# Reordering of the start-up sequence on the Activation, Vector and Tensor queues of a LIF block: first timestep, membrane loads, recurrent weight split and placement of the first pair's statistics

A Trainium2 kernel in raw Bass, reviewed for correctness before it was run.

## The reference

~~~python
import numpy as np
import jax
import jax.numpy as jnp
def _softmax(x, axis=-1):
    return jax.nn.softmax(x, axis=axis)
def _gelu(x):
    return jax.nn.gelu(x, approximate=True)
def _silu(x):
    return jax.nn.silu(x)
def _sigmoid(x):
    return jax.nn.sigmoid(x)
def _layernorm(x, axis=-1, eps=1e-5):
    m = jnp.mean(x, axis=axis, keepdims=True)
    v = jnp.var(x, axis=axis, keepdims=True)
    return (x - m) / jnp.sqrt(v + eps)
def _scatter_add(tgt, idx, src, axis=0):
    return tgt.at[idx].add(src)
def _segment_sum(src, seg, n):
    return jax.ops.segment_sum(src, seg, n)
kernel_name = 'mk_conv_preact_d1_conv_nchw8_9882b9'
def setup_inputs(seed: int = 0):
    np.random.seed(seed)
    _w = jnp.asarray
    def _rec_inputs():
        import jax
        import jax.numpy as jnp
        _gk = jax.random.key(seed)
        x = -0.000125 + 0.9999 * jax.random.normal(jax.random.fold_in(_gk, 1), (32, 8, 256, 512), jnp.float32)
        return x
    x = _rec_inputs()
    def _L0_conv_setup():
        import jax, jax.numpy as jnp
        import numpy as np
        T, B, N, D = (32, 8, 256, 512)
        TAU = 2.0
        VTH = 1.0
        ALPHA = 4.0
        def _spike(v):
            s = jax.nn.sigmoid(ALPHA * v)
            return s + jax.lax.stop_gradient((v > 0).astype(v.dtype) - s)
        key = jax.random.key(seed)
        k0, k1, k2 = jax.random.split(key, 3)
        scale = 1.0 / np.sqrt(D)
        return {'x': jax.random.normal(k0, (T, B, N, D), jnp.float32), 'tr_mx': jnp.zeros((B, N, D), jnp.float32), 'W_lif': jax.random.normal(k1, (D, D), jnp.float32) * scale, 'b_lif': jnp.zeros((D,), jnp.float32), 'W_rec': jax.random.normal(k2, (D, D), jnp.float32) * scale, 'b_rec': jnp.zeros((D,), jnp.float32)}
    _L0_conv_all = _L0_conv_setup()
    _L0_conv_in = {k: v for k, v in _L0_conv_all.items() if k in ('tr_mx', 'W_lif', 'b_lif', 'W_rec', 'b_rec', )}
    del _L0_conv_all
    return {
        "x": x,
        "L0_conv_tr_mx": _L0_conv_in["tr_mx"],
        "L0_conv_W_lif": _L0_conv_in["W_lif"],
        "L0_conv_b_lif": _L0_conv_in["b_lif"],
        "L0_conv_W_rec": _L0_conv_in["W_rec"],
        "L0_conv_b_rec": _L0_conv_in["b_rec"],
    }
def reference(x, L0_conv_tr_mx, L0_conv_W_lif, L0_conv_b_lif, L0_conv_W_rec, L0_conv_b_rec):
    import jax
    import jax.numpy as jnp
    def _L0_conv_ref(x, tr_mx, W_lif, b_lif, W_rec, b_rec):
        import jax, jax.numpy as jnp
        import numpy as np
        T, B, N, D = (32, 8, 256, 512)
        TAU = 2.0
        VTH = 1.0
        ALPHA = 4.0
        def _spike(v):
            s = jax.nn.sigmoid(ALPHA * v)
            return s + jax.lax.stop_gradient((v > 0).astype(v.dtype) - s)
        inp = jnp.einsum('tbnd,de->tbne', x, W_lif) + b_lif
        def step(mem, i_t):
            mem = mem + (i_t - mem) / TAU
            sp = _spike(mem - VTH)
            mem = mem * (1.0 - sp)
            return (mem, sp)
        _, sp_seq = jax.lax.scan(step, tr_mx, inp)
        g = x * (1.0 - sp_seq)
        rec_x = jnp.einsum('tbnd,dp->tbnp', g, W_rec) + b_rec
        return rec_x
    def _gn(v, G=4, eps=1e-5):
        B_, C_, H_, W_ = v.shape
        g = v.reshape(B_, G, C_ // G, H_, W_)
        m = jnp.mean(g, axis=(2, 3, 4), keepdims=True)
        s = jnp.var(g, axis=(2, 3, 4), keepdims=True)
        return ((g - m) / jnp.sqrt(s + eps)).reshape(v.shape)
    def _ln_c(v, eps=1e-6):
        m = jnp.mean(v, axis=1, keepdims=True)
        s = jnp.var(v, axis=1, keepdims=True)
        return (v - m) / jnp.sqrt(s + eps)
    def _ln_t(v, eps=1e-5):
        m = jnp.mean(v, axis=-1, keepdims=True)
        s = jnp.var(v, axis=-1, keepdims=True)
        return (v - m) / jnp.sqrt(s + eps)
    def _to_tokens(v):
        B_, C_, H_, W_ = v.shape
        return v.reshape(B_, C_, H_ * W_).transpose(0, 2, 1)
    def _from_tokens(t, like):
        B_, C_, H_, W_ = like.shape
        return t.transpose(0, 2, 1).reshape(B_, C_, H_, W_)
    x = x + _L0_conv_ref(_gn(x), L0_conv_tr_mx, L0_conv_W_lif, L0_conv_b_lif, L0_conv_W_rec, L0_conv_b_rec)
    return x
_drawn_inputs = setup_inputs
def setup_inputs(seed=0):
    import zlib
    import numpy as np
    out = dict(_drawn_inputs(seed))
    spreads = {'L0_conv_tr_mx': (0.0, 0.587), 'L0_conv_b_lif': (0.0, 0.1), 'L0_conv_b_rec': (0.0, 0.1)}
    factors = {}
    for name, (base, spread) in spreads.items():
        noise = np.random.default_rng([zlib.crc32(name.encode()), seed]).standard_normal(out[name].shape)
        drawn = base * np.exp(spread * noise) if base else spread * noise
        out[name] = jnp.asarray(drawn.astype(out[name].dtype))
    for name, factor in factors.items():
        out[name] = (out[name] * factor).astype(out[name].dtype)
    return out
~~~

## The kernel before

This version passed the check below.

~~~python
from contextlib import ExitStack
import concourse.bass as bass
from concourse import mybir
P = 128
QUAD = 32
BANK = 512
def lif_block(nc: bass.Bass, x, tr_mx, w_lif, b_lif, w_rec, b_rec, out):
    f32 = mybir.dt.float32
    f32r = mybir.dt.float32r
    bf16 = mybir.dt.bfloat16
    ALU = mybir.AluOpType
    ACT = mybir.ActivationFunctionType
    T, B, N, D = x.shape
    GROUPS = 4
    R = B // GROUPS * N
    TPP = R // P
    C = D // P
    Q = P // QUAD
    M = R // QUAD
    S = T * GROUPS
    EPS = 1e-5
    SLOTS = 4
    AHEAD_BLK = 4
    AHEAD_NAT = 2
    BLK_INC = 16 * Q
    assert R == BANK and D == BANK and TPP == C == Q == GROUPS == SLOTS == 4
    x_rows = x.rearrange("t b n d -> (t b n) d")
    x_blk = x_rows.rearrange("(s m i) (q f) -> s q i m f", m=M, i=QUAD, q=Q)
    x_nat = x_rows.rearrange("(s j p) d -> s p j d", p=P, j=TPP)
    out_nat = out.rearrange("t b n d -> (t b n) d").rearrange("(s j p) d -> s p j d", p=P, j=TPP)
    mem_blk = tr_mx.rearrange("b n d -> (b n) d").rearrange("(g m i) (q f) -> g q i m f", m=M, i=QUAD, q=Q)
    w_lif_rows = w_lif.rearrange("(q c i) e -> q i c e", q=Q, i=QUAD)
    w_rec_rows = w_rec.rearrange("(q c i) e -> q i c e", q=Q, i=QUAD)
    b_lif_rows = b_lif.rearrange("(q c i) -> q i c", q=Q, i=QUAD)
    with ExitStack() as ctx:
        def sb(name, shape, dt=f32):
            return ctx.enter_context(nc.sbuf_tensor(name, shape, dt))
        def pb(name):
            return ctx.enter_context(nc.psum_tensor(name, [P, BANK], f32))
        def sem(name):
            return ctx.enter_context(nc.semaphore(name))
        blk_ring = [sb(f"blk_ring{i}", [P, M, P]) for i in range(SLOTS)]
        nat_ring = [sb(f"nat_ring{i}", [P, TPP, D]) for i in range(SLOTS)]
        unused = sb("unused", [P, M * P], bf16)
        xT = [sb(f"xT{i}", [P, 2, C, R], f32r) for i in range(2)]
        gated = [sb(f"gated{i}", [P, 2, C, R], f32r) for i in range(2)]
        state = [sb(f"state{g}", [P, C, R]) for g in range(GROUPS)]
        u_buf = [sb(f"u{i}", [P, R]) for i in range(2)]
        wl = sb("wl", [P, 2, C, D], f32r)
        wr = sb("wr", [P, 2, C, D], f32r)
        b_rec_bc = sb("b_rec_bc", [P, D])
        b_lif_col = sb("b_lif_col", [P, C])
        averaging = sb("averaging", [P, P])
        minus_half = sb("minus_half", [P, 2])
        sums = sb("sums", [P, 2])
        squares = sb("squares", [P, 2])
        neg_mean = sb("neg_mean", [P, 2])
        var_eps = sb("var_eps", [P, 2])
        rstd = sb("rstd", [P, 2])
        shift = sb("shift", [P, 2])
        raw_w_lif, raw_w_rec = state[3], state[2]
        TB = 3
        xT_ps = [pb(f"xT_ps{i}") for i in range(TB)]
        y_ps = [pb(f"y_ps{i}") for i in range(2)]
        r_ps = [pb(f"r_ps{i}") for i in range(2)]
        stat_ps = pb("stat_ps")
        blk_loaded = [sem(f"blk_loaded{i}") for i in range(SLOTS)]
        nat_loaded = [sem(f"nat_loaded{i}") for i in range(SLOTS)]
        out_stored = [sem(f"out_stored{i}") for i in range(SLOTS)]
        w_lif_loaded = sem("w_lif_loaded")
        w_rec_loaded = sem("w_rec_loaded")
        b_lif_loaded = sem("b_lif_loaded")
        b_rec_loaded = sem("b_rec_loaded")
        mem_loaded = [sem(f"mem_loaded{g}") for g in range(GROUPS)]
        averaging_ready = sem("averaging_ready")
        half_ready = sem("half_ready")
        wl_hi_ready = sem("wl_hi_ready")
        wl_ready = sem("wl_ready")
        wr_hi_ready = sem("wr_hi_ready")
        wr_ready = sem("wr_ready")
        mem_transposed = sem("mem_transposed")
        sum_ready = sem("sum_ready")
        mean_ready = sem("mean_ready")
        neg_mean_ready = sem("neg_mean_ready")
        var_ready = sem("var_ready")
        var_eps_ready = sem("var_eps_ready")
        rstd_ready = sem("rstd_ready")
        shift_ready = sem("shift_ready")
        squares_ready = sem("squares_ready")
        xn_ready = sem("xn_ready")
        chunk_transposed = sem("chunk_transposed")
        hi_ready = sem("hi_ready")
        lo_ready = sem("lo_ready")
        y_ready = sem("y_ready")
        u_ready = sem("u_ready")
        gated_ready = sem("gated_ready")
        reset_done = sem("reset_done")
        state_ready = sem("state_ready")
        residual_ready = sem("residual_ready")
        r_ready = sem("r_ready")
        out_ready = sem("out_ready")
        block = ctx.enter_context(nc.Block())
        LOOP_FIRST = 4
        LOOPS = (S - AHEAD_BLK - LOOP_FIRST) // SLOTS
        LOOP_END = LOOPS * SLOTS
        LAST_Q = S - LOOP_END
        def has(b, q, d):
            return not isinstance(b, int) or 0 <= b + q + d < S
        def starts_pair(b, q):
            return q % 2 == 0 and has(b, q, 2)
        def dma_count(b, q, inc=16):
            return b * (inc // SLOTS) + inc * (q // SLOTS + 1)
        @block.sync
        def _(sp):
            def load_blk(b, q):
                for h in range(Q):
                    sp.dma_start(blk_ring[q % SLOTS][h * QUAD:(h + 1) * QUAD],
                                 x_blk[b + q, h]).then_inc(blk_loaded[q % SLOTS], 16)
            def load_nat(b, q):
                sp.dma_start(nat_ring[q % SLOTS][:], x_nat[b + q]).then_inc(nat_loaded[q % SLOTS], 16)
            def step(b, q):
                if has(b, q, AHEAD_BLK):
                    sp.wait_ge(chunk_transposed, (b + q) * C + C)
                    load_blk(b, q + AHEAD_BLK)
                if has(b, q, AHEAD_NAT):
                    if has(b, q, AHEAD_NAT - SLOTS):
                        sp.wait_ge(out_stored[(q + AHEAD_NAT) % SLOTS], dma_count(b, q + AHEAD_NAT - SLOTS))
                    else:
                        sp.wait_ge(mem_transposed, (b + q + AHEAD_NAT + 1) * C)
                    load_nat(b, q + AHEAD_NAT)
                if has(b, q, -1):
                    sp.wait_ge(out_ready, (b + q) * TPP)
                    sp.dma_start(out_nat[b + q - 1], nat_ring[(q - 1) % SLOTS][:]).then_inc(out_stored[(q - 1) % SLOTS], 16)
            load_blk(0, 0)
            for h in range(Q):
                sp.dma_start(raw_w_lif[h * QUAD:(h + 1) * QUAD], w_lif_rows[h]).then_inc(w_lif_loaded, 16)
            load_blk(0, 1)
            for h in range(Q):
                sp.dma_start(b_lif_col[h * QUAD:(h + 1) * QUAD], b_lif_rows[h],
                             allow_slow_non_contiguous=True).then_inc(b_lif_loaded, 16)
            for g in range(GROUPS):
                for h in range(Q):
                    sp.dma_start(nat_ring[g][h * QUAD:(h + 1) * QUAD].rearrange("p j d -> p (j d)").rearrange("p (m f) -> p m f", m=M),
                                 mem_blk[g, h]).then_inc(mem_loaded[g], 16)
                if g == 0:
                    sp.dma_start(b_rec_bc[:], b_rec.partition_broadcast(P)).then_inc(b_rec_loaded, 16)
                    for h in range(Q):
                        sp.dma_start(raw_w_rec[h * QUAD:(h + 1) * QUAD], w_rec_rows[h]).then_inc(w_rec_loaded, 16)
                    load_blk(0, 2)
                    load_blk(0, 3)
            for q in range(-AHEAD_NAT, 0):
                sp.wait_ge(mem_transposed, (q + AHEAD_NAT + 1) * C)
                load_nat(0, q + AHEAD_NAT)
            for q in range(LOOP_FIRST):
                step(0, q)
            with sp.Fori(0, LOOPS) as i:
                for q in range(LOOP_FIRST, LOOP_FIRST + SLOTS):
                    step(i * SLOTS, q)
            for q in range(LOOP_FIRST, LAST_Q + 1):
                step(LOOP_END, q)
            for i in range(SLOTS):
                sp.wait_ge(out_stored[i], 16 * (S // SLOTS))
        @block.gpsimd
        def _(pool):
            nc.gpsimd.memset(averaging[:], 1.0 / (R * D)).then_inc(averaging_ready, 1)
            nc.gpsimd.memset(minus_half[:], -0.5).then_inc(half_ready, 1)
            pool.wait_ge(half_ready, 1)
            def scales(b, q, n=2):
                cols = slice(q % 2, q % 2 + n)
                pool.wait_ge(var_eps_ready, b + q + n)
                nc.gpsimd.tensor_tensor(rstd[:, cols], var_eps[:, cols], minus_half[:, cols], ALU.pow).then_inc(rstd_ready, n)
                pool.wait_ge(rstd_ready, b + q + n)
                nc.gpsimd.tensor_tensor(shift[:, cols], neg_mean[:, cols], rstd[:, cols], ALU.mult).then_inc(shift_ready, n)
            def add_bias(b, q, j):
                if j == 0:
                    pool.wait_ge(nat_loaded[q % SLOTS], dma_count(b, q))
                rows = nat_ring[q % SLOTS][:, j, :]
                nc.gpsimd.tensor_tensor(rows, rows, b_rec_bc[:], ALU.add).then_inc(residual_ready, 1)
            def step(b, q):
                if has(b, q, 1):
                    add_bias(b, q + 1, 0)
                    add_bias(b, q + 1, 1)
                if starts_pair(b, q):
                    scales(b, q + 2)
                if has(b, q, 1):
                    add_bias(b, q + 1, 2)
                    add_bias(b, q + 1, 3)
            for q in range(2):
                scales(0, q, 1)
            pool.wait_ge(b_rec_loaded, 16)
            for j in range(TPP):
                add_bias(0, 0, j)
            for q in range(LOOP_FIRST):
                step(0, q)
            with pool.Fori(0, LOOPS) as i:
                for q in range(LOOP_FIRST, LOOP_FIRST + SLOTS):
                    step(i * SLOTS, q)
            for q in range(LOOP_FIRST, LAST_Q + 1):
                step(LOOP_END, q)
        @block.scalar
        def _(act):
            def hi_part(b, q, c):
                act.wait_ge(chunk_transposed, (b + q) * C + c + 1)
                nc.scalar.activation(xT[q % 2][:, 0, c, :], xT_ps[c % TB][:], ACT.Copy).then_inc(hi_ready, 1)
            def total(b, q, n=2):
                act.wait_ge(blk_loaded[q % SLOTS], dma_count(b, q, BLK_INC))
                if has(b, q, -1):
                    act.wait_ge(sum_ready if q % 2 and n == 2 else squares_ready, b + q)
                nc.scalar.activation(unused[:], blk_ring[q % SLOTS][:].rearrange("p m f -> p (m f)"), ACT.Copy,
                                     accum_out=sums[:, q % 2:q % 2 + 1]).then_inc(sum_ready, 1)
            def negate_means(b, q, n=2):
                cols = slice(q % 2, q % 2 + n)
                act.wait_ge(mean_ready, b + q + n)
                nc.scalar.activation(neg_mean[:, cols], stat_ps[:, cols], ACT.Copy, scale=-1.0).then_inc(neg_mean_ready, n)
            def deviations(b, q, n=2):
                if n == 1 or q % 2 == 0:
                    act.wait_ge(neg_mean_ready, b + q + n)
                else:
                    act.wait_ge(squares_ready, b + q)
                nc.scalar.activation(unused[:], blk_ring[q % SLOTS][:].rearrange("p m f -> p (m f)"), ACT.Square,
                                     bias=neg_mean[:, q % 2:q % 2 + 1],
                                     accum_out=squares[:, q % 2:q % 2 + 1]).then_inc(squares_ready, 1)
            def normalise(b, q, n=2):
                act.wait_ge(shift_ready, b + q + 1 if n == 1 else b + q - q % 2 + 2)
                slot = blk_ring[q % SLOTS]
                nc.scalar.activation(slot[:], slot[:], ACT.Identity, bias=shift[:, q % 2:q % 2 + 1],
                                     scale=rstd[:, q % 2:q % 2 + 1]).then_inc(xn_ready, 1)
            def halve(b, q, e):
                act.wait_ge(reset_done, (b + q) * C + e + 1)
                st = state[q % GROUPS][:, e, :]
                nc.scalar.activation(st, st, ACT.Identity, bias=b_lif_col[:, e:e + 1], scale=0.5).then_inc(state_ready, 1)
            def first_state(g):
                for e in range(C):
                    act.wait_ge(mem_transposed, g * C + e + 1)
                    st = state[g][:, e, :]
                    nc.scalar.activation(st, st, ACT.Identity, bias=b_lif_col[:, e:e + 1]).then_inc(state_ready, 1)
            def step(b, q):
                if starts_pair(b, q):
                    total(b, q + 2)
                    total(b, q + 3)
                if has(b, q, 1):
                    if has(b, q, -1):
                        act.wait_ge(gated_ready, (b + q) * C)
                    hi_part(b, q + 1, 0)
                    hi_part(b, q + 1, 1)
                if starts_pair(b, q):
                    negate_means(b, q + 2)
                    deviations(b, q + 2)
                if has(b, q, 1):
                    hi_part(b, q + 1, 2)
                    hi_part(b, q + 1, 3)
                if starts_pair(b, q):
                    deviations(b, q + 3)
                if has(b, q, -1):
                    for e in range(C):
                        halve(b, q - 1, e)
                if has(b, q, 2):
                    normalise(b, q + 2)
            total(0, 0, 1)
            negate_means(0, 0, 1)
            deviations(0, 0, 1)
            normalise(0, 0, 1)
            total(0, 1, 1)
            negate_means(0, 1, 1)
            deviations(0, 1, 1)
            for c in range(C):
                hi_part(0, 0, c)
            act.wait_ge(b_lif_loaded, 16 * Q)
            first_state(0)
            normalise(0, 1, 1)
            first_state(1)
            step(0, 0)
            first_state(2)
            first_state(3)
            for q in range(1, LOOP_FIRST):
                step(0, q)
            with act.Fori(0, LOOPS) as i:
                for q in range(LOOP_FIRST, LOOP_FIRST + SLOTS):
                    step(i * SLOTS, q)
            for q in range(LOOP_FIRST, LAST_Q + 1):
                step(LOOP_END, q)
        @block.vector
        def _(dve):
            def split_weight(raw, parts, ordered, loaded, hi_sem, both_sem, chunks=range(C)):
                dve.wait_ge(loaded, 16 * Q)
                for k in chunks:
                    hi, lo = ordered(parts[:, 0, k, :], False), ordered(parts[:, 1, k, :], False)
                    nc.vector.tensor_copy(hi, ordered(raw[:, k, :], True)).then_inc(hi_sem, 1)
                    dve.wait_ge(hi_sem, k + 1)
                    nc.vector.tensor_tensor(lo, ordered(raw[:, k, :], True), hi.bitcast(f32), ALU.subtract).then_inc(both_sem, 1)
            def by_feature_chunk(ap, raw):
                order = "p (q c i) -> p q c i" if raw else "p (c q i) -> p q c i"
                return ap.rearrange(order, q=Q, i=QUAD)
            def as_they_are(ap, raw):
                return ap
            def transpose_chunk(b, q, c):
                if c == 0:
                    dve.wait_ge(xn_ready, b + q + 1)
                if c == TB:
                    dve.wait_ge(lo_ready, (b + q) * C + 1)
                elif has(b, q, -1) and c == 0:
                    dve.wait_ge(lo_ready, (b + q) * C)
                nc.vector.transpose(xT_ps[c % TB][:], blk_ring[q % SLOTS][:, :, c * QUAD:(c + 1) * QUAD]
                                    ).then_inc(chunk_transposed, 1)
            def transpose_mem(g):
                dve.wait_ge(mem_loaded[g], 16 * Q)
                blocked = nat_ring[g][:].rearrange("p j d -> p (j d)").rearrange("p (m f) -> p m f", m=M)
                for c in range(C):
                    nc.vector.transpose(state[g][:, c, :], blocked[:, :, c * QUAD:(c + 1) * QUAD]).then_inc(mem_transposed, 1)
            def lo_part(b, q, c):
                dve.wait_ge(hi_ready, (b + q) * C + c + 1)
                nc.vector.tensor_tensor(xT[q % 2][:, 1, c, :], xT_ps[c % TB][:], xT[q % 2][:, 0, c, :].bitcast(f32),
                                        ALU.subtract).then_inc(lo_ready, 1)
            def spike(b, q, e):
                n = (b + q) * C + e + 1
                u, st = u_buf[e % 2], state[q % GROUPS][:, e, :]
                dve.wait_ge(y_ready, n)
                dve.wait_ge(state_ready, n)
                nc.vector.tensor_tensor(u[:], y_ps[e % 2][:], st, ALU.add).then_inc(u_ready, 1)
                dve.wait_ge(u_ready, n)
                nc.vector.scalar_tensor_tensor(gated[q % 2][:, :, e, :], u[:].unsqueeze(1).broadcast_to([P, 2, R]), 2.0,
                                               xT[q % 2][:, :, e, :].bitcast(f32), ALU.is_le, ALU.mult).then_inc(gated_ready, 1)
                nc.vector.scalar_tensor_tensor(st, u[:], 2.0, u[:], ALU.is_le, ALU.mult).then_inc(reset_done, 1)
            def output(b, q, j):
                dve.wait_ge(r_ready, (b + q) * TPP + j + 1)
                dve.wait_ge(residual_ready, (b + q) * TPP + j + 1)
                rows = nat_ring[q % SLOTS][:, j, :]
                nc.vector.tensor_tensor(rows, r_ps[j % 2][:], rows, ALU.add).then_inc(out_ready, 1)
            def add_eps(b, q, n=2):
                dve.wait_ge(var_ready, b + q + n)
                nc.vector.tensor_scalar(var_eps[:, q % 2:q % 2 + n], stat_ps[:, 2 + q % 2:2 + q % 2 + n], EPS, None,
                                        ALU.add).then_inc(var_eps_ready, n)
            def step(b, q):
                if has(b, q, 1):
                    transpose_chunk(b, q + 1, 0)
                    transpose_chunk(b, q + 1, 1)
                for part in range(4):
                    if has(b, q, 0):
                        spike(b, q, part)
                    if has(b, q, 1):
                        if part == 0:
                            lo_part(b, q + 1, 0)
                            transpose_chunk(b, q + 1, 2)
                            lo_part(b, q + 1, 1)
                            transpose_chunk(b, q + 1, 3)
                        if part == 1:
                            lo_part(b, q + 1, 2)
                            lo_part(b, q + 1, 3)
                    if has(b, q, -1):
                        output(b, q - 1, part)
                    if starts_pair(b, q) and part == 2:
                        add_eps(b, q + 2)
            split_weight(raw_w_lif, wl, by_feature_chunk, w_lif_loaded, wl_hi_ready, wl_ready, range(0, 2))
            add_eps(0, 0, 1)
            split_weight(raw_w_lif, wl, by_feature_chunk, w_lif_loaded, wl_hi_ready, wl_ready, range(2, C))
            for c in range(TB):
                transpose_chunk(0, 0, c)
            add_eps(0, 1, 1)
            for c in range(C):
                lo_part(0, 0, c)
                if c == 0:
                    transpose_chunk(0, 0, TB)
            transpose_mem(0)
            transpose_mem(1)
            split_weight(raw_w_rec, wr, as_they_are, w_rec_loaded, wr_hi_ready, wr_ready)
            step(0, 0)
            transpose_mem(2)
            transpose_mem(3)
            for q in range(1, LOOP_FIRST):
                step(0, q)
            with dve.Fori(0, LOOPS) as i:
                for q in range(LOOP_FIRST, LOOP_FIRST + SLOTS):
                    step(i * SLOTS, q)
            for q in range(LOOP_FIRST, LAST_Q + 1):
                step(LOOP_END, q)
        @block.tensor
        def _(pe):
            def means(b, q, n=2):
                pe.wait_ge(sum_ready, b + q + n)
                if has(b, q, -1):
                    pe.wait_ge(var_eps_ready, b + q)
                cols = slice(q % 2, q % 2 + n)
                nc.tensor.matmul(stat_ps[:, cols], averaging[:], sums[:, cols], start=True, stop=True).then_inc(mean_ready, n)
            def variances(b, q, n=2):
                pe.wait_ge(squares_ready, b + q + n)
                nc.tensor.matmul(stat_ps[:, 2 + q % 2:2 + q % 2 + n], averaging[:], squares[:, q % 2:q % 2 + n],
                                 start=True, stop=True).then_inc(var_ready, n)
            def lif_product(b, q, e):
                if has(b, q, -1) or e >= 2:
                    pe.wait_ge(u_ready, (b + q) * C + e - 1)
                hi, lo = xT[q % 2][:, 0], xT[q % 2][:, 1]
                cols = slice(e * P, (e + 1) * P)
                for k in range(C):
                    if e == 0:
                        pe.wait_ge(lo_ready, (b + q) * C + k + 1)
                    nc.tensor.matmul(y_ps[e % 2][:], wl[:, 1, k, cols], hi[:, k, :], start=k == 0, stop=False)
                    nc.tensor.matmul(y_ps[e % 2][:], wl[:, 0, k, cols], lo[:, k, :], start=False, stop=False)
                    last = nc.tensor.matmul(y_ps[e % 2][:], wl[:, 0, k, cols], hi[:, k, :], start=False, stop=k == C - 1)
                last.then_inc(y_ready, 1)
            def rec_product(b, q, j):
                if j == 0:
                    pe.wait_ge(gated_ready, (b + q) * C + C)
                if has(b, q, -1) or j >= 2:
                    pe.wait_ge(out_ready, (b + q) * TPP + j - 1)
                hi, lo = gated[q % 2][:, 0], gated[q % 2][:, 1]
                cols = slice(j * P, (j + 1) * P)
                for k in range(C):
                    nc.tensor.matmul(r_ps[j % 2][:], lo[:, k, cols], wr[:, 0, k, :], start=k == 0, stop=False)
                    nc.tensor.matmul(r_ps[j % 2][:], hi[:, k, cols], wr[:, 1, k, :], start=False, stop=False)
                    last = nc.tensor.matmul(r_ps[j % 2][:], hi[:, k, cols], wr[:, 0, k, :], start=False, stop=k == C - 1)
                last.then_inc(r_ready, 1)
            def step(b, q):
                for part in range(4):
                    if has(b, q, 0):
                        lif_product(b, q, part)
                    if has(b, q, -1):
                        rec_product(b, q - 1, part)
                    if starts_pair(b, q) and part == (0 if has(b, q, -1) else 1):
                        means(b, q + 2)
                    if starts_pair(b, q) and part == 2:
                        variances(b, q + 2)
            pe.wait_ge(averaging_ready, 1)
            for q in range(2):
                means(0, q, 1)
                variances(0, q, 1)
            pe.wait_ge(wl_ready, C)
            step(0, 0)
            pe.wait_ge(wr_ready, C)
            for q in range(1, LOOP_FIRST):
                step(0, q)
            with pe.Fori(0, LOOPS) as i:
                for q in range(LOOP_FIRST, LOOP_FIRST + SLOTS):
                    step(i * SLOTS, q)
            for q in range(LOOP_FIRST, LAST_Q + 1):
                step(LOOP_END, q)
_INS = ["x", "L0_conv_tr_mx", "L0_conv_W_lif", "L0_conv_b_lif", "L0_conv_W_rec", "L0_conv_b_rec"]
def kernel(**inputs):
    import numpy as _np
    import concourse.bacc as _bacc
    from concourse import mybir as _mybir
    from concourse.bass_utils import run_bass_kernel_spmd as _run
    nc = _bacc.Bacc("TRN2", target_bir_lowering=False, num_devices=1)
    arrays, args = {}, []
    for name in _INS:
        a = _np.ascontiguousarray(inputs[name])
        arrays[f"in_{name}_dram"] = a
        args.append(nc.dram_tensor(f"in_{name}_dram", a.shape, _mybir.dt.from_np(a.dtype), kind="ExternalInput").ap())
    out_shape = arrays["in_x_dram"].shape
    args.append(nc.dram_tensor("out_0_dram", out_shape, _mybir.dt.float32, kind="ExternalOutput").ap())
    lif_block(nc, *args)
    r = _run(nc, [arrays], core_ids=[0])
    return r.results[0]["out_0_dram"]
~~~

## The change

The change brings the first pipeline step forward. The Vector queue now runs `step(0, 0)` as soon as membrane group 0 is transposed, and the recurrent weight split and the other three membrane groups follow it. The Activation queue likewise normalises block 1 earlier and defers `first_state(1)` until after `step(0, 0)`. In that first step the mean and variance products for blocks 2 and 3 move one part later, through `means_after` and `variances_after`, so that the Tensor queue does not stall. Explicit waits on `wl_ready` and `wr_ready` protect the raw weights held in `state[3]` and `state[2]` before those buffers take membrane data.

~~~diff
--- before.py
+++ after.py
@@ -107,8 +107,12 @@
         def has(b, q, d):
             return not isinstance(b, int) or 0 <= b + q + d < S
         def starts_pair(b, q):
             return q % 2 == 0 and has(b, q, 2)
+        def means_after(b, q):
+            return 0 if has(b, q, -1) else 2
+        def variances_after(b, q):
+            return 2 if has(b, q, -1) else 3
         def dma_count(b, q, inc=16):
             return b * (inc // SLOTS) + inc * (q // SLOTS + 1)
         @block.sync
         def _(sp):
@@ -264,13 +268,13 @@
             negate_means(0, 1, 1)
             deviations(0, 1, 1)
             for c in range(C):
                 hi_part(0, 0, c)
+            normalise(0, 1, 1)
             act.wait_ge(b_lif_loaded, 16 * Q)
             first_state(0)
-            normalise(0, 1, 1)
+            step(0, 0)
             first_state(1)
-            step(0, 0)
             first_state(2)
             first_state(3)
             for q in range(1, LOOP_FIRST):
                 step(0, q)
@@ -347,9 +351,9 @@
                             lo_part(b, q + 1, 2)
                             lo_part(b, q + 1, 3)
                     if has(b, q, -1):
                         output(b, q - 1, part)
-                    if starts_pair(b, q) and part == 2:
+                    if starts_pair(b, q) and part == variances_after(b, q):
                         add_eps(b, q + 2)
             split_weight(raw_w_lif, wl, by_feature_chunk, w_lif_loaded, wl_hi_ready, wl_ready, range(0, 2))
             add_eps(0, 0, 1)
             split_weight(raw_w_lif, wl, by_feature_chunk, w_lif_loaded, wl_hi_ready, wl_ready, range(2, C))
@@ -360,11 +364,13 @@
                 lo_part(0, 0, c)
                 if c == 0:
                     transpose_chunk(0, 0, TB)
             transpose_mem(0)
+            step(0, 0)
+            split_weight(raw_w_rec, wr, as_they_are, w_rec_loaded, wr_hi_ready, wr_ready)
             transpose_mem(1)
-            split_weight(raw_w_rec, wr, as_they_are, w_rec_loaded, wr_hi_ready, wr_ready)
-            step(0, 0)
+            dve.wait_ge(wl_ready, C)
+            dve.wait_ge(wr_ready, C)
             transpose_mem(2)
             transpose_mem(3)
             for q in range(1, LOOP_FIRST):
                 step(0, q)
@@ -414,11 +420,11 @@
                     if has(b, q, 0):
                         lif_product(b, q, part)
                     if has(b, q, -1):
                         rec_product(b, q - 1, part)
-                    if starts_pair(b, q) and part == (0 if has(b, q, -1) else 1):
+                    if starts_pair(b, q) and part == means_after(b, q):
                         means(b, q + 2)
-                    if starts_pair(b, q) and part == 2:
+                    if starts_pair(b, q) and part == variances_after(b, q):
                         variances(b, q + 2)
             pe.wait_ge(averaging_ready, 1)
             for q in range(2):
                 means(0, q, 1)
~~~

## The check

The check is the build for the chip, then a run in the instruction-level simulator with its race detector on. The run must end, and the outputs must be finite and agree with the reference within bounds. The ways it can end:

A. it passes
B. a data race: two accesses to the same memory (SBUF, PSUM or DRAM) that nothing orders, a PSUM bank conflict among them
C. a semaphore race: a wait that different increments can meet, or an increment or clear that is not ordered with a wait and can change what the wait sees
D. deadlock or hang: instructions wait on each other for ever, whether the build finds the cycle, the simulator stops, or the run times out
E. NaN or inf turns up in an output or on the way
F. wrong values: finite, but they differ from the reference by more than the check allows
G. a read of memory that was never written or still holds another tile's data, or an access out of bounds
H. the build refuses the kernel: no space, an operand or instruction that the hardware rules do not allow, or a check of the builder such as low-precision accumulation
I. the chip stops the program with an error

## The review, before the run

**Scope.** With a symbolic `b`, or any block after 0, `has(b, q, -1)` is true. Then `means_after` is 0 and `variances_after` is 2, exactly the old parts. Only `step(0, 0)` and the prologue differ. Vector and Tensor call the same `variances_after`, so `add_eps` and `variances` stay matched.

**Raw weights in state[2] and state[3].** This is the clearest hazard. `transpose_mem(2)` overwrites `raw_w_rec`, which the Vector engine itself has just read. `step(0, 0)` no longer sits between them to supply an ordering wait. `dve.wait_ge(wr_ready, C)` covers it: the last of four increments comes from the last `lo` subtraction, the final reader. `dve.wait_ge(wl_ready, C)` does the same for `state[3]`. `transpose_mem(1)` runs before these waits but touches only `state[1]` and `nat_ring[1]`.

**Deadlock; the place that deserves the least trust.** `transpose_mem(1)` now follows Vector `step(0, 0)`. SP's `load_nat(0, 1)` waits for `mem_transposed` 8, so Pool's `add_bias(0, 1, 0)` stalls until then. Pool's `scales(0, 2)` is queued behind that, and Activation's `normalise(0, 2)` needs `shift_ready` 4. A cycle would need Vector `step(0, 0)` to depend on that scale, so each of its waits was traced:
- `transpose_chunk(0, 1, 0)` needs `xn_ready` 2. It comes from `normalise(0, 1, 1)`, fed by `scales(0, 1, 1)`, which Pool runs before any bias add.
- `spike(0, 0, e)` needs `state_ready` e+1 from `first_state(0)`, which needs `mem_transposed` 1 to 4.
- `lo_part(0, 1, 0)` and `lo_part(0, 1, 1)` need `hi_ready` 5 and 6. Those copies precede `negate_means(0, 2)` on Activation.
- `lo_part(0, 1, 2)` needs `hi_ready` 7, behind `negate_means`, hence `mean_ready` 4. Tensor issues `means(0, 2)` after `lif_product(0, 0, 2)`, which needs `u_ready` 1. `spike(0, 0, 0)` has already given that.
- `lif_product(0, 0, 3)` needs `u_ready` 2. `spike(0, 0, 1)` precedes `lo_part(0, 1, 2)`.
- `add_eps(0, 2)` needs `var_ready` 4, so `squares_ready` 4 from `deviations(0, 3)`. That sits before `normalise(0, 2)` on Activation.

Vector therefore finishes the step without Pool's `scales(0, 2)`, then transposes group 1, which releases SP, Pool and Activation. Groups 2 and 3 wait on nothing from Activation, so `first_state(1..3)` complete.

**Earlier `normalise(0, 1, 1)`.** It follows four `hi_part` calls. The fourth needs chunk 3, which needs `lo_ready` 1. Vector reaches that after `add_eps(0, 1, 1)`, whose variance comes from `deviations(0, 1, 1)`, issued before those copies. There is no cycle.

**Semaphore counts.** `state_ready` still runs group 0, 1, 2, 3 (16 increments) and only then `halve(0, 0, e)` from 17. `mem_transposed` still rises in group order. `mean_ready` and `var_ready` go 1, 2, 4. Each compute semaphore keeps a single producing queue.

**Statistics bank.** `means(0, 2)` waits for `var_eps_ready` 2 and `sum_ready` 4, so earlier Vector and Activation reads of `stat_ps` are done. `variances(0, 2)` waits for `squares_ready` 4, after `negate_means`. The next pair waits for `var_eps_ready` 4.

**Small columns.** `negate_means(0, 2)` overwrites `neg_mean` after `normalise(0, 1)` waited for `shift_ready` 2, so Pool's read is finished. `scales(0, 2)` overwrites `rstd` and `shift` behind `deviations(0, 3)`, later in Activation order than `normalise(0, 1)`.

**Other buffers.**
- `xT_ps`: reuse is still guarded by `lo_ready` 4 and 5.
- `xT[1]`: the first writes in `step(0, 0)` have no earlier reader.
- `u_buf`: the intervening `u_ready` waits order its reuse.
- `unused`: the `squares_ready`, `sum_ready` and `neg_mean_ready` waits order its writes.
- `wr`: Tensor still waits for `wr_ready` before `step(0, 1)`, where it is first used.
- `nat_ring`: refills are gated by `mem_transposed`, as before.

**Numerics and build.** There are no new compute instructions, shapes, dtypes or allocations. The arithmetic per element is unchanged.

Chances: A 93%, B 3%, C 0.5%, D 2%, E 0.3%, F 0.6%, G 0.3%, H 0.2%, I 0.1%.
Forecast: A

## The result

The version passed the check.

## An earlier try

An earlier version of this change failed with a data race:

~~~text
RaceCondition: Single-core race (core 0)
WRITE(state2) without proper synchronization with prior op READ(state2) which is DVE instruction #51, but this WRITE is only synchronized with DVE instructions through #50.
Prior Instruction I-952 : DVE TensorTensor wait:S[wr_hi_ready]>=4 out=[dt.float32r@wr_set+3584:[[4096, 128], [1, 512]]] in=[dt.float32@state2_set+1536:[[2048, 128], [1, 512]], dt.float32@wr_set+1536:[[4096, 128], [1, 512]]] op=AluOpType.subtract  update:S[wr_ready]++1
Current Instruction I-962 : DVE StreamTranspose out=[dt.float32@state2_set+1536:[[2048, 128], [1, 512]]] in=[dt.float32@nat_ring2_set+96:[[2048, 128], [128, 16], [1, 32]]]  update:S[mem_transposed]++1
~~~

From that version to this one:

~~~diff
--- before.py
+++ after.py
@@ -368,6 +368,8 @@
             step(0, 0)
             split_weight(raw_w_rec, wr, as_they_are, w_rec_loaded, wr_hi_ready, wr_ready)
             transpose_mem(1)
+            dve.wait_ge(wl_ready, C)
+            dve.wait_ge(wr_ready, C)
             transpose_mem(2)
             transpose_mem(3)
             for q in range(1, LOOP_FIRST):
~~~

## Which parts matter

Each of these was run through the same check:

- the change without its part at lines 268 to 272 (from `act.wait_ge(b_lif_loaded, 16 * Q)`) of the kernel before: deadlocked ("DeadlockException: Deadlock detected! / simulate(): machine quiescent with 15 timeline(s) still parked — deadlock: /   core 0 I-100: parked on SemWait { wait: SyncWait { sync_type: semaphore, id: 126, ant_name: Some("mem_transposed"), wait_mode: sem_ge_imm, wait_value: Some(8), wait_reg: None }, receive_overhead_ns: 0 }")
- the change without its part at lines 364 to 366 (from `transpose_mem(1)`) of the kernel before: passed the check

## Why

**Raw recurrent weights in `state[2]`.** `raw_w_rec` lives in `state[2]`. The last reader is the fourth subtraction in `split_weight(raw_w_rec, ...)`. `transpose_mem(2)` then writes the same bytes on the same queue. In the kernel before, `step(0, 0)` stood between them, and its `dve.wait_ge(u_ready, n)` waited on a later Vector instruction. The change moves that step ahead of the split.

The earlier try decides this place. It lacked the two waits, and the detector reported `WRITE(state2) without proper synchronization with prior op READ(state2) which is DVE instruction #51`, synchronized only through #50. The read is the subtraction at `state2_set+1536`, and the write is the transpose to that offset, chunk 3. The subtraction's own `wr_hi_ready>=4` wait covers the copy before it, which fits "through #50". Nothing covered the subtraction itself. `dve.wait_ge(wr_ready, C)` does: `wr_ready` reaches 4 only when the fourth subtraction completes.

**Raw LIF weights in `state[3]`.** `dve.wait_ge(wl_ready, C)` orders their last read before `transpose_mem(3)`. By the code, earlier waits already do this: Vector passes `u_ready` waits in `step(0, 0)` and `wr_hi_ready` waits in the second split, all on later Vector instructions. The wait therefore looks redundant. The earlier try stopped at `state2`, and leaving out this wait alone was not run.

**The Activation order.** Vector's `step(0, 0)` now comes before its `transpose_mem(1)`. In the full change, Activation has `step(0, 0)` before `first_state(1)`. The run that kept the old Activation order deadlocked:
- On Activation, `first_state(1)` stands before `step(0, 0)` and waits first for `mem_transposed` 5.
- On Vector, `lo_part(0, 1, 0)` stands in `step(0, 0)`, before `transpose_mem(1)`. It waits for `hi_ready` 5, which comes from `hi_part(0, 1, 0)` in Activation's `step(0, 0)`.
- So Activation waits for a transpose that Vector reaches only after the step, and Vector waits for a copy that Activation reaches only after `first_state(1)`.

The printed wait, `mem_transposed` 8, matches SP before `load_nat(0, 1)`. With the count at 4, Activation would stand at 5. SP is a waiter outside that two-queue cycle.

**Why the new order ends.** Activation can block at `normalise(0, 2)`, which needs `shift_ready` 4. That leads through Pool's `add_bias(0, 1, 0)` and SP's `load_nat(0, 1)` to `mem_transposed` 8. Everything Vector's `step(0, 0)` needs from Activation precedes that point: `xn_ready` 2, `state_ready` 1 to 4, `sum_ready` 4 for `means(0, 2)`, `hi_ready` 5 to 8, and `squares_ready` 4 for `variances(0, 2)`. SP issues blocks 2 and 3, the recurrent weights and all membrane loads before its first wait.

**Counts.** Moving Activation's step ahead of `first_state(1)` keeps `state_ready` in order because `halve` is guarded by `if has(b, q, -1):`, false at block 0.

**What is not settled.** The run without the part at lines 364 to 366 passed. Read as restoring the old Vector order, it shows that the new Activation order also works with the old Vector order. The earlier `normalise(0, 1, 1)` and the later statistics products were not left out by themselves. By the code neither is needed for the check, but this is not run.

## On a chip

The skill page "VectorE: DVE Perf Modes" reports measured stale data for a same-engine read-after-write with no semaphore; the hazard here is a write after a read on one engine, so nothing shown settles whether the unguarded version would go wrong on silicon. The simulator pass shows the waits satisfy its detector, and no chip run is shown.

## The review in hindsight

The review was right, and two steps decided it. It saw that "`step(0, 0)` no longer sits between them to supply an ordering wait" and saw that the `wr_ready` wait closes the gap; the earlier try failed at exactly that pair. It also named the deadlock risk as the place of least trust and traced the main waits of Vector's `step(0, 0)`, though `hi_ready` 8 and `y_ready` 1 and 2 have no line of their own.

There is one real gap in that trace. For `hi_ready` 5 and 6 it says only that "Those copies precede `negate_means(0, 2)` on Activation." That places them within Activation's step, but does not say why Activation reaches the step at all. The answer is that `first_state(1)`, with its wait for `mem_transposed` 5, moved behind `step(0, 0)`. The left-out run shows that the old Activation order deadlocks with the new Vector order. Placing Vector's `transpose_mem(1)` beside Activation's `first_state(1)` would have shown this from the code.

A smaller point: it says `wl_ready` "does the same for `state[3]`" without noting that later `u_ready` and `wr_hi_ready` waits on Vector already order that read.

## What to carry to other kernels

When a block of work moves on one engine's queue, find which waits inside it also ordered accesses around it, and replace them. Program order on one Vector queue did not satisfy the race detector here, and a wait on a helper's intermediate semaphore left its last instruction uncovered. When a producer moves behind a step on one queue, check, on every queue feeding that step, that its wait for that producer stands behind the instructions that feed the step; the run that kept the old Activation order deadlocked.
